# A change to a kernel

A Trainium2 kernel in raw Bass. Each change is traced through the code before it is run; then its result is given, and at the end why.

## The inputs

From the reference program:

~~~python
kernel_name = 'mk_conv_seq_d1_conv_nchw256_r2_a9ddb2'
~~~

The reference program's inputs, by name, type and shape:

~~~text
x: float32 [2, 128, 56, 56]
L0_conv_pos_w: float32 [128, 1, 3, 3]
L0_conv_pos_b: float32 [128]
L0_conv_n1_w: float32 [128]
L0_conv_n1_b: float32 [128]
L0_conv_n2_w: float32 [128]
L0_conv_n2_b: float32 [128]
L0_conv_wq_w: float32 [3, 128, 128]
L0_conv_wq_b: float32 [3, 128]
L0_conv_wk_w: float32 [3, 128, 128]
L0_conv_wk_b: float32 [3, 128]
L0_conv_wv_w: float32 [3, 128, 128]
L0_conv_wv_b: float32 [3, 128]
L0_conv_pj_w: float32 [3, 128, 128]
L0_conv_pj_b: float32 [3, 128]
L0_conv_s1_w: float32 [64, 128]
L0_conv_s1_b: float32 [64]
L0_conv_s2_w: float32 [1, 64]
L0_conv_s2_b: float32 [1]
L0_conv_g_w: float32 [3, 128]
L0_conv_g_b: float32 [3]
L0_conv_pin_w: float32 [512, 128]
L0_conv_dw_w: float32 [3, 3, 1, 512]
L0_conv_pout_w: float32 [128, 256]
~~~

## The kernel

This version passes the check below. Parts that the changes do not touch are left out, as marked.

~~~python
from contextlib import ExitStack
import numpy as np
import concourse.bass as bass
from concourse import mybir
F32 = mybir.dt.float32
BF16 = mybir.dt.bfloat16
U32 = mybir.dt.uint32
ALU = mybir.AluOpType
ACT = mybir.ActivationFunctionType
AX = mybir.AxisListType
ds = bass.ds
C = 128
IMAGES = 2
SIDE = 56
PIX = SIDE * SIDE
HEADS, DH = 8, 16
BLOCK = 8
# ... lines 18 to 21 left out
PAD = WIN // 2
PSIDE = SIDE + 2 * PAD
PPIX = PSIDE * PSIDE
BANDS = SIDE // BLOCK
BAND = BLOCK * SIDE
SUBC = 7
SUB = BLOCK * SUBC
SUBS = SIDE // SUBC
TILE = 2 * SUB
TILES = SUBS // 2
KROWS = BLOCK + WIN - 1
KCOLS = SUBC + WIN - 1
HCOLS = (7, KCOLS - 7)
HKEYS = [n * KROWS for n in HCOLS]
KEYS = max(HKEYS)
KBAND = KROWS * PSIDE
TCOLS = 2 * SUBC + WIN - 1
PAIRS = HEADS // 2
VH = DH + 1
VROW = HEADS * VH
QUAD = 32
KC = 2 * NBLK + 2 * TOPK
SC = PAIRS * KC
TERMS = ((0, 0), (0, 1), (1, 0), (1, 1), (0, 2), (2, 0))
# ... lines 46 to 51 stand in the diff
BIG = 2.0 ** 99
WNAMES = ("wq0", "wq1", "wq2", "wk0", "wk1", "wk2", "wv0", "wv1", "wv2", "pj0", "pj1")
WCOL = {n: C * k for k, n in enumerate(WNAMES)}
# ... lines 55 to 59 left out
V_POSW, V_POSB, V_N1W, V_N1B, V_N2W, V_N2B, V_BQ, V_BK, V_DW, V_S1B, V_S2, V_GW = 0, 9, 10, 11, 12, 13, 14, 17, 20, 56, 57, 58
NV = 61
R_BV, R_GB, R_S2B, NR = 0, 3 * C, 3 * C + 3, 3 * C + 4
CI, CH, CVM, CIO, CM, CD, CG, CE = 0, 128, 136, 204, 205, 208, 336, 464
NC32 = CE + SC
TAPS = [(dy, dx) for dy in (-1, 0, 1) for dx in (-1, 0, 1)]
SIDE_TAPS = [t for t in range(9) if t != 4]
# ... lines 67 to 85 left out
    X, x = np.arange(PSIDE).reshape(-1, 1), np.arange(SIDE).reshape(SUBS, 1, SUBC)
# ... lines 87 to 99 left out
def bc(ap, shape):
    return ap.broadcast_to(shape)
def build(nc, x, wts, vecs, rows, pjb, dwr, c32, cmask, out):
    ctx = ExitStack()
    with ctx:
        def sb(name, shape, dt=F32, stack=ctx):
            return stack.enter_context(nc.sbuf_tensor(name, shape, dt))
        sems = {}
        def sem(name):
            if name not in sems:
                sems[name] = ctx.enter_context(nc.semaphore(name))
            return sems[name]
# ... lines 112 to 114 left out
        v_flat = v_dram.rearrange("i r c v -> i (r c) v")
        PS = ctx.enter_context(nc.psum_tensor("banks", [128, 8, 512], F32))
        W = sb("W", [128, NW])
        vec = sb("vec", [128, NV])
        row = sb("row", [1, NR])
        pjrow = sb("pjrow", [3, C])
        cst = sb("cst", [128, NC32])
        identb = sb("identb", [TILE, TILE], BF16)
        ones = sb("ones", [128, 128])
        meanw = sb("meanw", [128, 128])
        epsc = sb("epsc", [128, 1])
        X = sb("X", [128, IMAGES, PIX])
        G = sb("G", [TILE, IMAGES, BANDS, 12, 4])
        c1 = sb("c1", [128, 8])
        att = ctx.enter_context(ExitStack())
        FP = sb("FP", [128, IMAGES, PSIDE, PSIDE], F32, att)
        XT = sb("XT", [128, IMAGES, PIX], F32, att)
        GB = FP[:].rearrange("p i r c -> p (i r c)")[:, 0:IMAGES * PIX].rearrange("p (i n) -> p i n", i=IMAGES)
        early = ctx.enter_context(ExitStack())
        XH = sb("XH", [128, IMAGES, PIX], BF16, early)
        XL = sb("XL", [128, IMAGES, PIX], BF16, early)
# ... lines 136 to 141 left out
        BV2 = sb("BV2", [124, C], F32, early)
        def xt(img):
            return XT[:, img, :]
        with ExitStack() as s1:
# ... lines 146 to 155 left out
            k1 = sb("k1", [128, TOPK], F32, s1)
            KM = sb("KM", [128, PAIRS, KC], F32, s1)
            bq35 = sb("bq35", [128, 2, 35], F32, s1)
# ... lines 159 to 168 stand in the diff
            cg = sb("cg", [TILE, 3], F32, s1)
            xc = [sb(f"xc{n}", [128, BAND], F32, s1) for n in range(2)]
            sq = [sb(f"sq{n}", [128, BAND], F32, s1) for n in range(2)]
            ls = [sb(f"ls{n}", [4, BAND], F32, s1) for n in range(2)]
            ls2 = [sb(f"ls2{n}", [4, SUBS, 2, SUB], F32, s1) for n in range(2)]
# ... lines 174 to 176 left out
        with ExitStack() as s2:
# ... lines 178 to 180 left out
            MV = [sb(f"MV{n}", [35, TILE], BF16, s2) for n in range(2)]
            PC = [sb(f"PC{n}", [KC, PAIRS * TILE], F32, s2) for n in range(2)]
# ... lines 183 to 187 left out
        with ExitStack() as s3:
            K = [sb(f"K{m}", [128, HEADS * KBAND + 64], BF16, s3) for m in range(IMAGES)]
            Q = [sb(f"Q{m}", [128, HEADS, BAND], BF16, s3) for m in range(IMAGES)]
# ... lines 191 to 195 left out
            OB = [sb(f"OB{n}", [128, 2, BAND], F32, s3) for n in range(2)]
            RD = sb("RD", [128, 2, BAND], F32, s3)
            ON = [sb(f"ON{n}", [128, 2, BAND], F32, s3) for n in range(2)]
            yt = sb("yt", [128, BAND], F32, s3)
            stage = sb("stage", [128, KBAND + BAND], F32, s3)
        att.close()
        with ExitStack() as s4:
# ... lines 203 to 217 stand in the diff
            return vec[0:p, col:col + n]
        LOADS = 6
        block = ctx.enter_context(nc.Block())
        pjobs = [(m, "k", h * KBAND // 2, KBAND // 2) for m in range(IMAGES) for h in range(2 * BANDS)]
        pjobs += [(m, "q", b * BAND, BAND) for m in range(IMAGES) for b in range(BANDS)]
        NPJ = len(pjobs)
        vjobs = [(m, g, min(4, 31 - 4 * g)) for m in range(IMAGES) for g in range(8)]
# ... lines 225 to 230 stand in the diff
        def each_tile(i, last, emit):
            for k in range(CLAG if last else CB):
# ... lines 233 to 299 left out
        def run_window(eng, body):
            body(0, range(-PRE, WB))
            with eng.Fori(1, BANDS - 1) as i:
                body(i, range(0, WB))
            body(BANDS - 1, range(0, WB))
# ... lines 305 to 316 stand in the diff
            t, r = turn_of(i, n, per)
            return per * i + n, t, r
        def kband(i, img):
# ... lines 320 to 343 stand in the diff
                done = sem(f"band_loaded{img}")
                kb, qb = ds(i * KBAND, KBAND), ds(i * BAND, BAND)
                kd = K[img][:, 0:HEADS * KBAND].rearrange("p (h n) -> p h n", h=HEADS)
                for t, (a, b) in enumerate(TERMS):
                    sp.dma_start(kd[DH * t:DH * (t + 1), :, :], k_dram[b, :, img, kb].rearrange("(h d) n -> d h n", h=HEADS)).then_inc(done, 16)
                    sp.dma_start(Q[img][DH * t:DH * (t + 1), :, :], q_dram[a, :, img, qb].rearrange("(h d) n -> d h n", h=HEADS)).then_inc(done, 16)
            def body(i, ks):
                smax = {k: before for k, kind, n, slot, before, last_use in pa_list(i, range(ks.start, ks.stop)) if kind == "S"}
                for k in ks:
# ... lines 353 to 364 left out
                    if k % 2 == 0:
                        s = wjob(i, k // 2 + 2, WB // 2, WTOT // 2)
                        if s is not None:
# ... lines 368 to 372 left out
                            for h in range(2):
                                c0 = SUBC * c + HCOLS[0] * h
                                src = v_dram[img, ds(t * BLOCK, KROWS), c0:c0 + HCOLS[h], :].rearrange("r c v -> c r v")
                                sp.dma_start(Vw[r % 4][0:HKEYS[h], h, :], src).then_inc(sem(f"w_values{r % 4}"), 16)
                    if k % 16 == 0:
                        nj = wjob(i, k // 16 + 1, 2, 2 * BANDS)
                        if nj is not None:
                            prev = wjob(i, k - 1)
                            if prev is not None:
                                sp.wait_ge(sem("w_scores"), prev[0] + 1)
                            load_band(nj[1], nj[2])
            load_band(0, 0)
# ... lines 385 to 391 stand in the diff
                sp.dma_start(out[m, :, b * BAND:(b + 1) * BAND], zo[n % 2][:]).then_inc(sem(f"z_stored{n % 2}"), 16)
            for n in range(2):
                sp.wait_ge(sem(f"z_stored{n}"), 16 * (IMAGES * BANDS // 2))
        @block.gpsimd
        def _(pool):
            g = nc.gpsimd
            g.memset(ones[:], 1.0).then_inc(sem("consts"), 1)
            g.memset(meanw[:], 1.0 / C).then_inc(sem("consts"), 1)
            g.memset(epsc[:], EPS).then_inc(sem("consts"), 1)
# ... lines 401 to 416 stand in the diff
            g.memset(cst35[32:35, :], 1.0).then_inc(sem("c_consts"), 1)
            for n in range(2):
# ... lines 419 to 425 left out
            def w_body(i, ks):
                for k, kind, n, slot, before, last_use in pa_list(i, ks):
                    if kind == "D":
# ... lines 429 to 431 left out
                            pool.wait_ge(sem("w_y"), num - 1)
# ... lines 433 to 449 stand in the diff
            tr = nc.tensor.transpose
# ... lines 451 to 457 stand in the diff
            mm(bank(0, 64, 98), w("s1", 64), blk2, start=True, stop=True).then_inc(sem("p_hid"), 1)
            for m in range(IMAGES):
                last = tr(bank(1, NBLK, C, C * m), blk[:, m, :], ident)
            last.then_inc(sem("p_blkT"), 1)
            pe.wait_ge(sem("hid"), 1)
            mm(bank(0, 1, 98, 128), v(V_S2, 1, 64), hs[:], start=True, stop=True).then_inc(sem("p_score"), 1)
# ... lines 464 to 471 left out
            for m in range(IMAGES):
# ... lines 473 to 476 left out
                for n, name in enumerate(("wv0", "wv1")):
                    mm(bank(1, KC, C, C * n), R[:, m, :], w(name), start=True, stop=False)
                    last = mm(bank(1, KC, C, C * n), ones[0:1, 0:KC], row[0:1, C * n:C * (n + 1)], start=False, stop=True)
# ... lines 480 to 487 left out
            mm(bank(4, 124, C), ones[0:1, 0:124], row[0:1, 2 * C:3 * C], start=True, stop=True)
            mm(bank(4, TILE, 3, 256), n1rep[:], v(V_GW, 3), start=True, stop=False)
# ... lines 490 to 526 stand in the diff
                    for s in range(SUBS):
                        tr(bank(2, TILE, 4, 4 * s), ls2[q % 2][:, s, :, :].rearrange("p a n -> p (a n)"), ident[0:4, 0:4])
# ... lines 529 to 535 stand in the diff
                for k in range(CLAG if tail else CB):
                    a = at(i, k, 0, CB, CT)
                    if a:
# ... lines 539 to 542 left out
                        xs = ds(t * BAND + c * TILE, TILE)
# ... lines 544 to 603 left out
            def w_body(i, ks):
                lst = pa_list(i, ks)
                for k in ks:
# ... lines 607 to 660 left out
                    for _, kind, n, slot, before, last_use in mine:
# ... lines 662 to 668 left out
                        if kind == "Y":
# ... lines 670 to 672 left out
                            for u in range(2):
                                last = mm(PS[:, 2 * slot, 0:BAND], w("pj2", C, C * u), ON[r][:, u, :], start=(u == 0), stop=(u == 1))
                            last.then_inc(sem("w_slot"), 1)
            run_window(pe, w_body)
            pe.wait_ge(sem("w_y"), 2 * BANDS)
            job = 0
# ... lines 679 to 684 stand in the diff
                        last = mm(bank((5, 0)[z % 2], C, BAND), w("pout", C, C * g2), U[g2][:, z % URING, :], start=(g2 == 0), stop=(g2 == 1))
                    last.then_inc(sem("z_proj"), 1)
                q = z - 1
                if 0 <= q < ZB:
                    m, b = divmod(q, BANDS)
                    pe.wait_ge(sem("z_sum"), q + 1)
                    if q >= 2:
                        pe.wait_ge(sem("z_centred"), q - 1)
                    mm(bank((6, 1)[q % 2], C, BAND), meanw[:], X[:, m, b * BAND:(b + 1) * BAND], start=True, stop=True).then_inc(sem("z_mean"), 1)
                q = z - 2
                if 0 <= q < ZB:
                    pe.wait_ge(sem("z_square"), q + 1)
                    if q >= 1:
                        pe.wait_ge(sem("z_std"), q)
                    mm(bank(7, C, BAND), meanw[:], zq[q % 2][:], start=True, stop=True).then_inc(sem("z_var"), 1)
            for u in range(UNITS):
                for m, grp in PINS.get(u, []):
                    for b in range(BANDS):
                        if job >= 2:
                            pe.wait_ge(sem("t_read"), job - 1)
                        mm(bank(job % 2, C, BAND), w("pin", C, C * grp), X[:, m, b * BAND:(b + 1) * BAND], start=True, stop=True).then_inc(sem("t_proj"), 1)
                        job += 1
# ... lines 707 to 722 stand in the diff
            for z in range(ZLAST, ZSTEPS):
                z_step(z)
# ... lines 725 to 760 stand in the diff
            act.wait_ge(sem("g_shifted"), 1)
# ... lines 762 to 810 left out
            def z_step(z):
                q = z - 3
                if 0 <= q < ZB:
                    act.wait_ge(sem("z_scaled"), q + 1)
                    if q >= 2:
                        act.wait_ge(sem(f"z_stored{q % 2}"), 16 * (q // 2))
                    a(zo[q % 2][:], sd[q % 2][:], ACT.Identity, bias=v(V_N2B)).then_inc(sem("z_ready"), 1)
                q = z - 2
                if 0 <= q < ZB:
                    act.wait_ge(sem("z_var"), q + 1)
                    if q >= 2:
                        act.wait_ge(sem("z_ready"), q - 1)
                    a(sd[q % 2][:], PS[:, 7, 0:BAND], ACT.Sqrt, bias=epsc[:]).then_inc(sem("z_std"), 1)
                q = z - 1
                if 0 <= q < ZB:
                    act.wait_ge(sem("z_centred"), q + 1)
                    if q >= 2:
                        act.wait_ge(sem("z_var"), q - 1)
                    a(zq[q % 2][:], zc[q % 2][:], ACT.Square).then_inc(sem("z_square"), 1)
            for u in range(UNITS):
                for m, grp in PINS.get(u, []):
# ... lines 832 to 863 stand in the diff
        def _(dve):
            ve = nc.vector
            chain = [0]
            def link(ins):
# ... lines 868 to 874 stand in the diff
            dve.wait_ge(sem("c1"), 3)
            def tap(t, src, dst, wcol):
                dy, dx = TAPS[t]
                ro, rn = max(0, -dy), SIDE - abs(dy)
                co, cn = max(0, -dx), SIDE - abs(dx)
# ... lines 880 to 890 stand in the diff
                dve.wait_ge(sem("conv_done"), m + 1)
# ... lines 892 to 897 stand in the diff
            link(ve.tensor_scalar(score[:], PS[0:1, 0, 128:128 + 98].rearrange("p (i n) -> p i n", i=IMAGES), row[0:1, R_S2B:R_S2B + 1], None, ALU.add))
            for m in range(IMAGES):
                link(ve.max(top[:, m, :], score[:, m, :]))
# ... lines 901 to 905 left out
            ve.tensor_scalar(gl[:, 0, 0:3], v(V_GW, 3), v(V_N1W), None, ALU.mult).then_inc(sem("c1"), 1)
            ve.memset(gl[:, 1, 3:4], 1.0 / C).then_inc(sem("c1"), 1)
# ... lines 908 to 917 left out
            for m in range(IMAGES):
# ... lines 919 to 940 left out
                for part in range(3):
                    link(ve.tensor_copy(chb[:], cs[:]))
                    dst = ES[m] if part == 2 else ch[part]
                    link(ve.scalar_tensor_tensor(out=dst[:], in0=chb[:], scalar=cst[0:35, CM + part:CM + part + 1], in1=prev, op0=ALU.mult, op1=ALU.add))
                    prev = ch[part][:]
                    if part < 2:
                        link(ve.tensor_tensor(cs[:], cs[:], chb[:], ALU.subtract))
# ... lines 948 to 987 stand in the diff
            dve.wait_ge(sem("g_std"), 1)
            link(ve.reciprocal(gst[:], gst[:]))
            link(ve.tensor_tensor(g3, g3, bc(gst[:].unsqueeze(2), [TILE, NG, 3]), ALU.mult))
            link(ve.tensor_tensor(g3, g3, bc(cg[:].unsqueeze(1), [TILE, NG, 3]), ALU.add))
            link(ve.tensor_reduce(gmx[:], g3, AX.X, ALU.max))
            ve.tensor_tensor(g3, g3, bc(gmx[:].unsqueeze(2), [TILE, NG, 3]), ALU.subtract).then_inc(sem("g_shifted"), 1)
# ... lines 994 to 1060 left out
            def w_body(i, ks):
                lst = pa_list(i, ks)
                for k in ks:
                    mine = [e for e in lst if e[0] == k]
                    def paj(kinds):
                        for _, kind, n, slot, before, last_use in mine:
# ... lines 1067 to 1094 left out
                            if kind == "Y":
# ... lines 1096 to 1100 left out
                                xs = XT[:, r, ds(t * BAND, BAND)].rearrange("p (s r c) -> p s r c", s=SUBS, c=SUBC)
                                dve.wait_ge(sem("w_slot_read"), before + 1)
                                ve.tensor_tensor(o, yt[:].rearrange("p (s r c) -> p s r c", s=SUBS, c=SUBC), xs, ALU.add).then_inc(sem("w_y"), 1)
                    paj("ASDY")
            run_window(dve, w_body)
# ... lines 1106 to 1117 stand in the diff
                dve.wait_ge(sem("x2_read"), 2 * n + 2)
                for grp in range(2):
                    un = U[grp][:, n % URING, :]
                    ve.tensor_tensor(un, AC[ACID[m, grp]][:, b * BAND:(b + 1) * BAND], un, ALU.mult).then_inc(sem("hidden"), 1)
            def z_step(z):
                if z < ZB:
                    m, b = divmod(z, BANDS)
                    dve.wait_ge(sem("z_proj"), z + 1)
                    xs = X[:, m, b * BAND:(b + 1) * BAND]
                    ve.tensor_tensor(xs, PS[:, (5, 0)[z % 2], 0:BAND], xs, ALU.add).then_inc(sem("z_sum"), 1)
                q = z - 2
                if 0 <= q < ZB:
                    dve.wait_ge(sem("z_std"), q + 1)
                    ve.reciprocal(sd[q % 2][:], sd[q % 2][:]).then_inc(sem("z_rstd"), 1)
                    dve.wait_ge(sem("z_rstd"), q + 1)
                    dve.wait_ge(sem("z_centred"), q + 1)
                    ve.scalar_tensor_tensor(out=sd[q % 2][:], in0=zc[q % 2][:], scalar=v(V_N2W), in1=sd[q % 2][:], op0=ALU.mult, op1=ALU.mult).then_inc(sem("z_scaled"), 1)
                q = z - 1
                if 0 <= q < ZB:
                    m, b = divmod(q, BANDS)
                    dve.wait_ge(sem("z_mean"), q + 1)
                    if q >= 2:
# ... lines 1140 to 1146 stand in the diff
                dve.wait_ge(sem("t_full"), BANDS * (q + 1))
                ti = T[grp][:].rearrange("p (r c) -> p r c", c=SIDE)
                ai = AC[ACID[m, grp]][:].rearrange("p (r c) -> p r c", c=SIDE)
                for n, t in enumerate(SIDE_TAPS):
# ... lines 1151 to 1155 left out
                    step = 8 * grp + n
# ... lines 1157 to 1177 left out
    vecs = np.zeros((128, NV), np.float32)
# ... lines 1179 to 1189 left out
    dwr = np.ascontiguousarray(a["dw_w"].reshape(9, 2 * HID)[:, HID:]).reshape(1, 9 * HID)
    c32, cmask = shape_constants()
# ... lines 1192 to 1198 left out
~~~

## The check

Each version is built for the chip and then run in the instruction-level simulator with its race detector on. The run must end, and the outputs must be finite and agree with the reference within bounds. A version can fail by a data race, a semaphore race, a deadlock, NaN or inf, wrong values, a read of memory that it has not written, or a refusal by the build. The simulator fills memory that was never written with NaN and refuses most reads of bytes that still belong to an earlier tile. The race detector takes semaphore waits and drains, with what follows from them, as order. Queue order serves between TensorE's matmuls and transposes, except in the row-tile case below; on another engine it does not order a compute instruction's write after an earlier compute instruction's read, whatever the distance. It also counts as data races, when nothing orders them, two engines on one PSUM bank and 32-partition quadrant, reads included; two matmuls from different row tiles of one tiling mode into one bank and quadrant; and two Pool instructions in which different Q7 cores both read or both write the same 16 partitions, the cores being counted from each operand's start partition. A wait on an engine's compute instruction covers its earlier compute instructions. Most reads of SBUF or PSUM bytes last written under another tensor's name are refused, padding included.

## Change 1, to the kernel above

~~~diff
--- before.py
+++ after.py
@@ -46,6 +46,7 @@
 MASK0 = len(TERMS) * DH
 SHIFT0 = 126
 HID = 2 * C
+RING = 4
 URING = 9
 SCALE = float(DH) ** -0.5
 EPS = 1e-6
@@ -159,10 +160,10 @@
             cs = sb("cs", [35, SC], F32, s1)
             ch = [sb(f"ch{n}", [35, SC], F32, s1) for n in range(3)]
             chb = sb("chb", [35, SC], BF16, s1)
-            pk = [sb(f"pk{n}", [128, 3, 512], BF16, s1) for n in range(2)]
-            pf = [sb(f"pf{n}", [128, 512], F32, s1) for n in range(2)]
-            pr = sb("pr", [128, 512], F32, s1)
-            pq = sb("pq", [128, 512], F32, s1)
+            pk = [sb(f"pk{n}", [128, 3, BAND], BF16, s1) for n in range(RING)]
+            pf = [sb(f"pf{n}", [128, BAND], F32, s1) for n in range(RING)]
+            pr = [sb(f"pr{n}", [128, BAND], F32, s1) for n in range(3)]
+            diag = sb("diag", [128, 9, C], F32, s1)
             vst = [sb(f"vst{n}", [124, 4, VROW], F32, s1) for n in range(2)]
             gl = sb("gl", [128, 2, 4], F32, s1)
             n1rep = sb("n1rep", [128, TILE], F32, s1)
@@ -203,15 +204,12 @@
             T = [sb(f"T{n}", [128, PIX], F32, s4) for n in range(2)]
             AC = [sb(f"AC{n}", [128, PIX], F32, s4) for n in range(3)]
             U = [sb(f"U{n}", [128, URING, BAND], F32, s4) for n in range(2)]
-            YH = sb("YH", [128, IMAGES, SIDE + 2, SIDE + 2], BF16, s4)
-            YL = sb("YL", [128, IMAGES, SIDE + 2, SIDE + 2], BF16, s4)
-            WTH = sb("WTH", [128, 9, HID], BF16, s4)
-            WTL = sb("WTL", [128, 9, HID], BF16, s4)
+            YP = sb("YP", [128, IMAGES, SIDE + 2, SIDE + 2], F32, s4)
+            WT = sb("WT", [128, 9, HID], F32, s4)
             zc = [sb(f"zc{n}", [128, BAND], F32, s4) for n in range(2)]
             zq = [sb(f"zq{n}", [128, BAND], F32, s4) for n in range(2)]
             sd = [sb(f"sd{n}", [128, BAND], F32, s4) for n in range(2)]
             zo = [sb(f"zo{n}", [128, BAND], F32, s4) for n in range(2)]
-        WT = AC[2][:, 0:9 * HID].rearrange("p (t o) -> p t o", t=9)
         def w(name, n=C, off=0):
             return W[:, WCOL[name] + off:WCOL[name] + off + n]
         def v(col, n=1, p=128):
@@ -225,6 +223,10 @@
         NVJ = len(vjobs)
         gjobs = [(m, b) for m in range(IMAGES) for b in range(BANDS)]
         NGJ = len(gjobs)
+        assert NPJ == 3 * NGJ
+        VPLACES = sorted([3 * k + 1 for k in range(NGJ)] + [2, 5])
+        assert len(VPLACES) == NVJ
+        PBANKS = (5, 6, 3)
         CT = IMAGES * BANDS * TILES
         CB = IMAGES * TILES
         CLAG = 5
@@ -305,12 +307,12 @@
             body(BANDS, range(0, 28))
         ZB = IMAGES * BANDS
         UNITS = 2 * ZB
-        PINS = {0: [(0, 0), (0, 1)], 6: [(1, 0)], 15: [(1, 1)]}
+        PINS = {0: [(0, 0), (0, 1)], 5: [(1, 0)], 14: [(1, 1)]}
         ACID = {(0, 0): 0, (0, 1): 1, (1, 0): 2, (1, 1): 0}
-        ZSTEP = {17 + z: z for z in range(BANDS)} | {UNITS - 3 + z: BANDS + z for z in range(3)}
-        ZLAST = BANDS + 3
+        ZSTEP = {15 + z: z for z in range(UNITS - 15)}
+        ZLAST = UNITS - 15
         ZSTEPS = ZB + 3
-        GELUS = {9: 0, 24: 1}
+        GELUS = {8: 0, 21: 1}
         def wjob(i, n, per=WB, total=WTOT):
             if isinstance(i, int) and not 0 <= per * i + n < total:
                 return None
@@ -320,24 +322,27 @@
             return (i, img)
         @block.sync
         def _(sp):
+            sp.dma_start(vec[:], vecs).then_inc(sem("vec_loaded"), 16)
             sp.dma_start(X[:, 0, :], x[0]).then_inc(sem("x0_loaded"), 16)
-            sp.dma_start(vec[:], vecs).then_inc(sem("loaded"), 16)
+            sp.dma_start(cst[:], c32).then_inc(sem("cst_loaded"), 16)
+            sp.dma_start(X[:, 1, :], x[1]).then_inc(sem("x1_loaded"), 16)
             sp.dma_start(W[:], wts).then_inc(sem("loaded"), 16)
-            sp.dma_start(X[:, 1, :], x[1]).then_inc(sem("x1_loaded"), 16)
             sp.dma_start(row[:], rows).then_inc(sem("loaded"), 16)
             sp.dma_start(pjrow[:], pjb).then_inc(sem("loaded"), 16)
-            sp.dma_start(cst[:], c32).then_inc(sem("loaded"), 16)
             for n, (m, which, at0, cols) in enumerate(pjobs):
+                if n in VPLACES:
+                    j = VPLACES.index(n)
+                    vm, g, k = vjobs[j]
+                    sp.wait_ge(sem("v_ready"), j + 1)
+                    dst = v_flat[vm, 496 * g:496 * g + 124 * k, :].rearrange("(t p) v -> p t v", p=124)
+                    sp.dma_start(dst, vst[j % 2][:, 0:k, :]).then_inc(sem(f"v_stored{j % 2}"), 16)
                 sp.wait_ge(sem("parts_ready"), n + 1)
                 dst = (k_dram if which == "k" else q_dram)[:, :, m, at0:at0 + cols]
-                sp.dma_start(dst.rearrange("t c n -> c t n"), pk[n % 2][:, :, 0:cols]).then_inc(sem(f"parts_stored{n % 2}"), 16)
-            for n, (m, g, k) in enumerate(vjobs):
-                sp.wait_ge(sem("v_ready"), n + 1)
-                dst = v_flat[m, 496 * g:496 * g + 124 * k, :].rearrange("(t p) v -> p t v", p=124)
-                sp.dma_start(dst, vst[n % 2][:, 0:k, :]).then_inc(sem(f"v_stored{n % 2}"), 16)
+                sp.dma_start(dst.rearrange("t c n -> c t n"), pk[n % RING][:, :, 0:cols]).then_inc(sem(f"parts_stored{n % RING}"), 16)
             sp.wait_ge(sem("c_added"), CT)
+            for n in range(RING):
+                sp.wait_ge(sem(f"parts_stored{n}"), 16 * len(range(n, NPJ, RING)))
             for n in range(2):
-                sp.wait_ge(sem(f"parts_stored{n}"), 16 * (NPJ // 2))
                 sp.wait_ge(sem(f"v_stored{n}"), 16 * (NVJ // 2))
             sp.dma_start(stage[96:128, :], cmask).then_inc(sem("stage_loaded"), 16)
             def load_band(i, img):
@@ -385,7 +390,7 @@
             sp.wait_ge(sem("stacks"), 4)
             run_window(sp, body)
             sp.wait_ge(sem("w_y"), 2 * BANDS)
-            sp.dma_start(AC[2][:, 0:9 * HID], bc(dwr, [128, 9 * HID])).then_inc(sem("taps_loaded"), 16)
+            sp.dma_start(WT[:].rearrange("p t o -> p (t o)"), bc(dwr, [128, 9 * HID])).then_inc(sem("taps_loaded"), 16)
             for n in range(IMAGES * BANDS):
                 m, b = divmod(n, BANDS)
                 sp.wait_ge(sem("z_ready"), n + 1)
@@ -401,16 +406,29 @@
             for n in range(2):
                 g.memset(vst[n][:], 1.0).then_inc(sem("consts"), 1)
             for m in range(IMAGES):
-                pool.wait_ge(sem("conv_done"), m + 1)
+                if m == 0:
+                    pool.wait_ge(sem("conv_done"), 1)
+                else:
+                    pool.wait_ge(sem("pos_read"), BANDS)
                 mid = slice(PAD, PAD + SIDE)
                 g.tensor_copy(FP[:, m, mid, 0:PAD], bc(FP[:, m, mid, PAD:PAD + 1], [128, SIDE, PAD])).then_inc(sem("sides"), 1)
                 g.tensor_copy(FP[:, m, mid, PAD + SIDE:PSIDE], bc(FP[:, m, mid, PAD + SIDE - 1:PAD + SIDE], [128, SIDE, PAD])).then_inc(sem("sides"), 1)
                 pool.wait_ge(sem("sides"), 2 * m + 2)
                 g.tensor_copy(FP[:, m, 0:PAD, :], bc(FP[:, m, PAD:PAD + 1, :], [128, PAD, PSIDE])).then_inc(sem("padded"), 1)
                 g.tensor_copy(FP[:, m, PAD + SIDE:PSIDE, :], bc(FP[:, m, PAD + SIDE - 1:PAD + SIDE, :], [128, PAD, PSIDE])).then_inc(sem("padded"), 1)
+            for n, (m, which, at0, cols) in enumerate(pjobs):
+                pool.wait_ge(sem("second_part"), n + 1)
+                p = pk[n % RING]
+                g.tensor_tensor(p[:, 2, 0:cols], pr[n % 3][:, 0:cols], p[:, 1, 0:cols], ALU.subtract).then_inc(sem("parts_ready"), 1)
+                if n % 3 == 2:
+                    gm, b = gjobs[n // 3]
+                    pool.wait_ge(sem("high"), gm + 1)
+                    cols = slice(b * BAND, (b + 1) * BAND)
+                    g.tensor_tensor(XL[:, gm, cols], XT[:, gm, cols], XH[:, gm, cols], ALU.subtract).then_inc(sem("split"), 1)
             pool.wait_ge(sem("setup_done"), 2)
+            for n in range(RING):
+                pool.wait_ge(sem(f"parts_stored{n}"), 16 * len(range(n, NPJ, RING)))
             for n in range(2):
-                pool.wait_ge(sem(f"parts_stored{n}"), 16 * (NPJ // 2))
                 pool.wait_ge(sem(f"v_stored{n}"), 16 * (NVJ // 2))
             g.memset(cst35[:], 0.0).then_inc(sem("c_consts0"), 1)
             pool.wait_ge(sem("c_consts0"), 1)
@@ -433,17 +451,11 @@
                         g.tensor_tensor(ON[r][:], OB[r][:], RD[:], ALU.mult).then_inc(sem("w_norm"), 1)
             run_window(pool, w_body)
             pool.wait_ge(sem("w_y"), 2 * BANDS)
-            for y in (YH, YL):
-                g.memset(y[:, :, 0:SIDE + 2:SIDE + 1, :], 0.0).then_inc(sem("y_border"), 1)
-                g.memset(y[:, :, 1:SIDE + 1, 0:SIDE + 2:SIDE + 1], 0.0).then_inc(sem("y_border"), 1)
-            for m in range(IMAGES):
-                for b in range(BANDS):
-                    xs = X[:, m, b * BAND:(b + 1) * BAND].rearrange("p (r c) -> p r c", c=SIDE)
-                    inner = slice(1 + BLOCK * b, 1 + BLOCK * (b + 1)), slice(1, 1 + SIDE)
-                    if m:
-                        g.tensor_copy(YH[:, m, inner[0], inner[1]], xs).then_inc(sem("y_high"), 1)
-                    pool.wait_ge(sem("y_high"), m * BANDS + b + 1)
-                    g.tensor_tensor(YL[:, m, inner[0], inner[1]], xs, YH[:, m, inner[0], inner[1]], ALU.subtract).then_inc(sem("y_low"), 1)
+            g.memset(YP[:, :, 0:SIDE + 2:SIDE + 1, :], 0.0).then_inc(sem("y_border"), 1)
+            g.memset(YP[:, :, 1:SIDE + 1, 0:SIDE + 2:SIDE + 1], 0.0).then_inc(sem("y_border"), 1)
+            for b in range(BANDS):
+                xs = X[:, 1, b * BAND:(b + 1) * BAND].rearrange("p (r c) -> p r c", c=SIDE)
+                g.tensor_copy(YP[:, 1, 1 + BLOCK * b:1 + BLOCK * (b + 1), 1:1 + SIDE], xs).then_inc(sem("y1_padded"), 1)
         @block.tensor
         def _(pe):
             mm = nc.tensor.matmul
@@ -451,7 +463,21 @@
             ident = cst[:, CI:CI + 128]
             def bank(b, p=128, n=512, at0=0):
                 return PS[0:p, b, at0:at0 + n]
-            pe.wait_ge(sem("loaded"), 16 * 5)
+            pe.wait_ge(sem("x1_loaded"), 16)
+            pe.wait_ge(sem("diag"), 9)
+            x1r = X[:, 1, :].rearrange("p (r c) -> p r c", c=SIDE)
+            for b in range(BANDS):
+                if b >= 2:
+                    pe.wait_ge(sem("pos_read"), b - 1)
+                dst = bank(3 + b % 2, C, BAND).rearrange("p (r c) -> p r c", c=SIDE)
+                for t in [4] + SIDE_TAPS:
+                    dy, dx = TAPS[t]
+                    lo, hi = max(BLOCK * b, -dy), min(BLOCK * (b + 1), SIDE - dy)
+                    co, cn = max(0, -dx), SIDE - abs(dx)
+                    last = mm(dst[:, lo - BLOCK * b:hi - BLOCK * b, co:co + cn], diag[:, t, :], x1r[:, lo + dy:hi + dy, co + dx:co + dx + cn],
+                              start=(t == 4), stop=(t == SIDE_TAPS[-1]), skip_group_check=True)
+                last.then_inc(sem("pos_conv"), 1)
+            pe.wait_ge(sem("loaded"), 16 * 3)
             pe.wait_ge(sem("consts"), 5)
             pe.wait_ge(sem("blk_ready"), 1)
             blk2 = blk[:].rearrange("p i n -> p (i n)")
@@ -490,37 +516,40 @@
             mm(bank(4, TILE, 3, 256), ones[0:1, 0:TILE], row[0:1, R_GB:R_GB + 3], start=False, stop=True).then_inc(sem("p_rows"), 1)
             pe.wait_ge(sem("padded"), 4)
             pe.wait_ge(sem("tile_order"), IMAGES * BANDS)
+            pe.wait_ge(sem("rows_read"), 1)
             for n, (m, which, at0, cols) in enumerate(pjobs):
-                if n >= 2:
-                    pe.wait_ge(sem("proj_read"), n - 1)
+                if n >= 3:
+                    pe.wait_ge(sem("proj_read"), n - 2)
                 if which == "k":
                     b, h = divmod(at0 // (KBAND // 2), 2)
                     src = FP[:, m, BLOCK * b:BLOCK * b + KROWS, PSIDE // 2 * h:PSIDE // 2 * (h + 1)].rearrange("p r c -> p c r")
-                    dst = bank(5 + n % 2, C, cols).rearrange("p (c r) -> p c r", r=KROWS)
+                    dst = bank(PBANKS[n % 3], C, cols).rearrange("p (c r) -> p c r", r=KROWS)
                 else:
-                    src, dst = xt(m)[:, at0:at0 + cols], bank(5 + n % 2, C, cols)
+                    src, dst = xt(m)[:, at0:at0 + cols], bank(PBANKS[n % 3], C, cols)
                 mm(dst, w("wk2" if which == "k" else "wq2"), src, start=True, stop=True).then_inc(sem("proj"), 1)
-            for n, (m, g, k) in enumerate(vjobs):
-                if n >= 1:
-                    pe.wait_ge(sem("v_ready"), n)
-                for t in range(k):
-                    pos = FP[:, m, 8 * g + 2 * t:8 * g + 2 * t + 2, :].rearrange("p r c -> p (r c)")
-                    last = mm(bank(7, 124, C, C * t), pos, w("wv2"), start=True, stop=True)
-                last.then_inc(sem("vals"), 1)
-            for n in range(NGJ + 1):
-                if n < NGJ:
-                    m, b = gjobs[n]
-                    if n >= 1:
-                        pe.wait_ge(sem("g_centred"), n)
-                    mm(bank(0, C, BAND), meanw[:], xt(m)[:, b * BAND:(b + 1) * BAND], start=True, stop=True).then_inc(sem("g_mean"), 1)
-                if n >= 1:
-                    q = n - 1
+                if n in VPLACES:
+                    j = VPLACES.index(n)
+                    vm, g, k = vjobs[j]
+                    if j >= 1:
+                        pe.wait_ge(sem("v_ready"), j)
+                    for t in range(k):
+                        pos = FP[:, vm, 8 * g + 2 * t:8 * g + 2 * t + 2, :].rearrange("p r c -> p (r c)")
+                        last = mm(bank(7, 124, C, C * t), pos, w("wv2"), start=True, stop=True)
+                    last.then_inc(sem("vals"), 1)
+                q, step = divmod(n, 3)
+                gm, b = gjobs[q]
+                if step == 0:
+                    if q >= 1:
+                        pe.wait_ge(sem("g_centred"), q)
+                    mm(bank(0, C, BAND), meanw[:], xt(gm)[:, b * BAND:(b + 1) * BAND], start=True, stop=True).then_inc(sem("g_mean"), 1)
+                if step == 1:
                     pe.wait_ge(sem("g_square"), q + 1)
                     pe.wait_ge(sem("g_centred"), q + 1)
                     if q >= 1:
                         pe.wait_ge(sem("g_logits_read"), q)
                     mm(bank(1, 4, BAND), gl[:, 0, :], xc[q % 2][:], start=True, stop=False)
                     mm(bank(1, 4, BAND), gl[:, 1, :], sq[q % 2][:], start=False, stop=True).then_inc(sem("g_logits"), 1)
+                if step == 2:
                     pe.wait_ge(sem("g_logits_read"), q + 1)
                     if q >= 1:
                         pe.wait_ge(sem("g_stored"), q)
@@ -529,7 +558,7 @@
                     for s in range(TILES):
                         last = tr(bank(2, TILE, 4, 32 + 4 * s), ls[q % 2][:, s * TILE:(s + 1) * TILE], ident[0:4, 0:4])
                     last.then_inc(sem("g_byquery"), 1)
-            pe.wait_ge(sem("split"), 2)
+            pe.wait_ge(sem("split"), NGJ)
             pe.wait_ge(sem("c_consts"), 3)
             pe.wait_ge(sem("gates"), 1)
             def c_body(i, tail):
@@ -679,6 +708,8 @@
             def z_step(z):
                 if z < ZB:
                     pe.wait_ge(sem("hidden"), 2 * z + 2)
+                    if z == 1:
+                        pe.wait_ge(sem("t_read"), 2 * IMAGES * BANDS)
                     if z >= 2:
                         pe.wait_ge(sem("z_sum"), z - 1)
                     for g2 in range(2):
@@ -707,16 +738,15 @@
                 n, grp = divmod(u, 2)
                 m, b = divmod(n, BANDS)
                 if u == 0:
-                    pe.wait_ge(sem("taps_split"), 2)
-                    pe.wait_ge(sem("y_border"), 4)
-                pe.wait_ge(sem("y_low"), m * BANDS + min(b + 2, BANDS))
+                    pe.wait_ge(sem("taps"), 1)
+                    pe.wait_ge(sem("y_border"), 2)
+                pe.wait_ge(sem(f"y{m}_padded"), min(b + 2, BANDS))
                 if u >= 3:
                     pe.wait_ge(sem("x2_read"), u - 2)
                 dst = bank(2 + u % 3, C, BAND).rearrange("p (r c) -> p r c", c=SIDE)
                 for t, (dy, dx) in enumerate(TAPS):
-                    for wp, yp in ((WTH, YH), (WTH, YL), (WTL, YH)):
-                        last = mm(dst, wp[:, t, C * grp:C * (grp + 1)], yp[:, m, BLOCK * b + 1 + dy:BLOCK * (b + 1) + 1 + dy, 1 + dx:1 + dx + SIDE],
-                                  start=(t == 0 and yp is YH and wp is WTH), stop=(t == 8 and wp is WTL))
+                    last = mm(dst, WT[:, t, C * grp:C * (grp + 1)], YP[:, m, BLOCK * b + 1 + dy:BLOCK * (b + 1) + 1 + dy, 1 + dx:1 + dx + SIDE],
+                              start=(t == 0), stop=(t == 8))
                 last.then_inc(sem("x2_conv"), 1)
                 if u in ZSTEP:
                     z_step(ZSTEP[u])
@@ -725,36 +755,48 @@
         @block.scalar
         def _(act):
             a = nc.scalar.activation
-            act.wait_ge(sem("loaded"), 16 * 5)
+            act.wait_ge(sem("vec_loaded"), 16)
+            act.wait_ge(sem("cst_loaded"), 16)
+            act.wait_ge(sem("c1"), 1)
+            for t in range(9):
+                a(diag[:, t, :], cst[:, CI:CI + C], ACT.Copy, scale=c1[:, 0:1] if t == 4 else v(V_POSW + t)).then_inc(sem("diag"), 1)
+            def tile_order(m):
+                for b in range(BANDS):
+                    src = FP[:, m, PAD + BLOCK * b:PAD + BLOCK * (b + 1), PAD:PAD + SIDE].rearrange("p r (s c) -> p s r c", c=SUBC)
+                    dst = XT[:, m, b * BAND:(b + 1) * BAND].rearrange("p (s r c) -> p s r c", s=SUBS, c=SUBC)
+                    a(dst, src, ACT.Copy).then_inc(sem("tile_order"), 1)
+            for b in range(BANDS):
+                act.wait_ge(sem("pos_conv"), b + 1)
+                dst = FP[:, 1, PAD + BLOCK * b:PAD + BLOCK * (b + 1), PAD:PAD + SIDE]
+                a(dst, PS[:, 3 + b % 2, 0:BAND].rearrange("p (r c) -> p r c", c=SIDE), ACT.Identity, bias=v(V_POSB)).then_inc(sem("pos_read"), 1)
+                if b == 4:
+                    act.wait_ge(sem("conv_done"), 1)
+                    tile_order(0)
+            act.wait_ge(sem("pos_read"), BANDS)
+            tile_order(1)
             act.wait_ge(sem("p_hid"), 1)
             a(hs[:], PS[0:64, 0, 0:98], ACT.Gelu, bias=v(V_S1B, 1, 64)).then_inc(sem("hid"), 1)
             a(identb[:], cst[0:TILE, CI:CI + TILE], ACT.Copy).then_inc(sem("identb"), 1)
             for m in range(IMAGES):
-                act.wait_ge(sem("conv_done"), m + 1)
-                for b in range(BANDS):
-                    src = FP[:, m, PAD + BLOCK * b:PAD + BLOCK * (b + 1), PAD:PAD + SIDE].rearrange("p r (s c) -> p s r c", c=SUBC)
-                    dst = XT[:, m, b * BAND:(b + 1) * BAND].rearrange("p (s r c) -> p s r c", s=SUBS, c=SUBC)
-                    a(dst, src, ACT.Copy).then_inc(sem("tile_order"), 1)
-            for m in range(IMAGES):
                 act.wait_ge(sem("tile_order"), BANDS * (m + 1))
                 a(XH[:, m, :], xt(m), ACT.Copy).then_inc(sem("high"), 1)
+            act.wait_ge(sem("c1"), 3)
             for n, (m, which, at0, cols) in enumerate(pjobs):
                 act.wait_ge(sem("proj"), n + 1)
-                if n >= 2:
-                    act.wait_ge(sem("parts_ready"), n - 1)
-                    act.wait_ge(sem(f"parts_stored{n % 2}"), 16 * (n // 2))
-                ps = PS[:, 5 + n % 2, 0:cols]
-                if n == 0:
-                    act.wait_ge(sem("c1"), 3)
+                if n >= RING:
+                    act.wait_ge(sem("residual"), n - RING + 1)
+                    act.wait_ge(sem(f"parts_stored{n % RING}"), 16 * (n // RING))
+                ps = PS[:, PBANKS[n % 3], 0:cols]
                 bias = v(V_BK + 2) if which == "k" else c1[:, 2:3]
                 sc = 1.0 if which == "k" else SCALE
-                a(pf[n % 2][:, 0:cols], ps, ACT.Identity, bias=bias, scale=sc).then_inc(sem("proj_full"), 1)
-                a(pk[n % 2][:, 0, 0:cols], ps, ACT.Identity, bias=bias, scale=sc).then_inc(sem("proj_read"), 1)
-            for n in range(NGJ):
-                act.wait_ge(sem("g_centred"), n + 1)
-                if n >= 2:
-                    act.wait_ge(sem("g_logits"), n - 1)
-                a(sq[n % 2][:], xc[n % 2][:], ACT.Square).then_inc(sem("g_square"), 1)
+                a(pf[n % RING][:, 0:cols], ps, ACT.Identity, bias=bias, scale=sc).then_inc(sem("proj_full"), 1)
+                a(pk[n % RING][:, 0, 0:cols], ps, ACT.Identity, bias=bias, scale=sc).then_inc(sem("proj_read"), 1)
+                q, step = divmod(n, 3)
+                if step == 0:
+                    act.wait_ge(sem("g_centred"), q + 1)
+                    if q >= 2:
+                        act.wait_ge(sem("g_logits"), q - 1)
+                    a(sq[q % 2][:], xc[q % 2][:], ACT.Square).then_inc(sem("g_square"), 1)
             act.wait_ge(sem("g_stored"), NGJ)
             g4 = G[:].rearrange("p i b s k -> p (i b s) k")
             a(gst[:], g4[:, :, 3], ACT.Sqrt, bias=epsc[0:TILE, :]).then_inc(sem("g_std"), 1)
@@ -832,32 +874,27 @@
                     ac = AC[ACID[m, grp]]
                     if m == 1:
                         act.wait_ge(sem("conv2"), 1 + grp)
-                    if (m, grp) == (1, 1):
-                        act.wait_ge(sem("hidden"), 2 * BANDS)
                     for b in range(BANDS):
                         act.wait_ge(sem("t_proj"), job + 1)
                         cols = slice(b * BAND, (b + 1) * BAND)
                         a(T[grp][:, cols], PS[:, job % 2, 0:BAND], ACT.Copy).then_inc(sem("t_full"), 1)
-                        if (m, grp) == (1, 0) and b == 0:
-                            act.wait_ge(sem("taps_split"), 2)
+                        if (m, grp) == (1, 1):
+                            act.wait_ge(sem("hidden"), 2 * b + 2)
                         a(ac[:, cols], PS[:, job % 2, 0:BAND], ACT.Copy, scale=v(V_DW + 9 * grp + 4)).then_inc(sem("t_read"), 1)
                         job += 1
-                    if (m, grp) == (0, 0):
-                        act.wait_ge(sem("taps"), 1)
-                        a(WTH[:], WT, ACT.Copy).then_inc(sem("taps_high"), 1)
                 n, grp = divmod(u, 2)
                 act.wait_ge(sem("x2_conv"), u + 1)
                 if n >= URING:
                     act.wait_ge(sem("z_proj"), n - URING + 1)
                 a(U[grp][:, n % URING, :], PS[:, 2 + u % 3, 0:BAND], ACT.Copy).then_inc(sem("x2_read"), 1)
+                if u in ZSTEP:
+                    z_step(ZSTEP[u])
                 if u in GELUS:
                     m = GELUS[u]
                     for grp in range(2):
                         act.wait_ge(sem("conv2"), 2 * m + grp + 1)
                         ac = AC[ACID[m, grp]]
                         a(ac[:], ac[:], ACT.Gelu).then_inc(sem("gelu"), 1)
-                if u in ZSTEP:
-                    z_step(ZSTEP[u])
             for z in range(ZLAST, ZSTEPS):
                 z_step(z)
         @block.vector
@@ -868,7 +905,7 @@
                 chain[0] += 1
                 ins.then_inc(sem("v_chain"), 1)
                 dve.wait_ge(sem("v_chain"), chain[0])
-            dve.wait_ge(sem("loaded"), 16 * 5)
+            dve.wait_ge(sem("vec_loaded"), 16)
             ve.tensor_scalar(c1[:, 0:1], v(V_POSW + 4), 1.0, None, ALU.add).then_inc(sem("c1"), 1)
             ve.memset(gl[:], 0.0).then_inc(sem("c1"), 1)
             ve.tensor_scalar(c1[:, 2:3], v(V_BQ + 2), SCALE, None, ALU.mult).then_inc(sem("c1"), 1)
@@ -880,11 +917,14 @@
                 o = dst(ro, rn, co, cn)
                 return ve.scalar_tensor_tensor(out=o, in0=src(ro + dy, rn, co + dx, cn), scalar=v(wcol + t), in1=o, op0=ALU.mult, op1=ALU.add)
             for m in range(IMAGES):
-                dve.wait_ge(sem(f"x{m}_loaded"), 16)
-                xi = X[:, m, :].rearrange("p (r c) -> p r c", c=SIDE)
                 inner = FP[:, m, PAD:PAD + SIDE, PAD:PAD + SIDE]
-                link(ve.tensor_scalar(inner, xi, c1[:, 0:1], v(V_POSB), ALU.mult, ALU.add))
-                for t in SIDE_TAPS:
+                if m == 0:
+                    dve.wait_ge(sem("x0_loaded"), 16)
+                    xi = X[:, m, :].rearrange("p (r c) -> p r c", c=SIDE)
+                    link(ve.tensor_scalar(inner, xi, c1[:, 0:1], v(V_POSB), ALU.mult, ALU.add))
+                else:
+                    dve.wait_ge(sem("pos_read"), BANDS)
+                for t in SIDE_TAPS if m == 0 else []:
                     link(tap(t, lambda r, rn, c, cn: xi[:, r:r + rn, c:c + cn], lambda r, rn, c, cn: inner[:, r:r + rn, c:c + cn], V_POSW))
                 ve.tensor_reduce(bs1[:, m, :, :], inner.rearrange("p r (b c) -> p r b c", c=BLOCK), AX.X, ALU.add).then_inc(sem("conv_done"), 1)
             for m in range(IMAGES):
@@ -892,6 +932,8 @@
                 src = bs1[:, m, :, :].rearrange("p (y r) b -> p y b r", r=BLOCK)
                 link(ve.tensor_reduce(blk[:, m, :].rearrange("p (y b) -> p y b", b=NBS), src, AX.X, ALU.add))
             ve.tensor_scalar(blk[:], blk[:], 1.0 / BLOCK ** 2, None, ALU.mult).then_inc(sem("blk_ready"), 1)
+            dve.wait_ge(sem("loaded"), 16 * 3)
+            dve.wait_ge(sem("cst_loaded"), 16)
             dve.wait_ge(sem("p_blkT"), 1)
             ve.tensor_copy(blkT[:], PS[0:NBLK, 1, 0:2 * C].rearrange("p (i c) -> p i c", i=IMAGES)).then_inc(sem("blkT"), 1)
             dve.wait_ge(sem("p_score"), 1)
@@ -948,40 +990,46 @@
                 ve.memset(c1[:, 4 + m:5 + m], 0.0).then_inc(sem("attn_ops"), 1)
             dve.wait_ge(sem("p_rows"), 1)
             link(ve.tensor_copy(BV2[:], PS[0:124, 4, 0:C]))
-            link(ve.tensor_copy(cg[:], PS[0:TILE, 4, 256:259]))
-            for m in range(IMAGES):
-                dve.wait_ge(sem("high"), m + 1)
-                ve.tensor_tensor(XL[:, m, :], xt(m), XH[:, m, :], ALU.subtract).then_inc(sem("split"), 1)
-            for n, (m, which, at0, cols) in enumerate(pjobs):
-                dve.wait_ge(sem("proj_read"), n + 1)
-                dve.wait_ge(sem("proj_full"), n + 1)
+            ve.tensor_copy(cg[:], PS[0:TILE, 4, 256:259]).then_inc(sem("rows_read"), 1)
+            for n in range(NPJ + 1):
+                if n < NPJ:
+                    cols = pjobs[n][3]
+                    dve.wait_ge(sem("proj_read"), n + 1)
+                    dve.wait_ge(sem("proj_full"), n + 1)
+                    if n >= 3:
+                        dve.wait_ge(sem("parts_ready"), n - 2)
+                    ve.tensor_tensor(pr[n % 3][:, 0:cols], pf[n % RING][:, 0:cols], pk[n % RING][:, 0, 0:cols], ALU.subtract).then_inc(sem("residual"), 1)
+                    q, step = divmod(n, 3)
+                    gm, b = gjobs[q]
+                    if step == 0:
+                        dve.wait_ge(sem("g_mean"), q + 1)
+                        if q >= 2:
+                            dve.wait_ge(sem("g_logits"), q - 1)
+                        ve.tensor_tensor(xc[q % 2][:], xt(gm)[:, b * BAND:(b + 1) * BAND], PS[:, 0, 0:BAND], ALU.subtract).then_inc(sem("g_centred"), 1)
                 if n >= 1:
-                    dve.wait_ge(sem("parts_ready"), n)
-                p, f = pk[n % 2], pf[n % 2]
-                link(ve.tensor_tensor(pr[:, 0:cols], f[:, 0:cols], p[:, 0, 0:cols], ALU.subtract))
-                link(ve.tensor_copy(p[:, 1, 0:cols], pr[:, 0:cols]))
-                ve.tensor_tensor(p[:, 2, 0:cols], pr[:, 0:cols], p[:, 1, 0:cols], ALU.subtract).then_inc(sem("parts_ready"), 1)
-            for n, (m, g, k) in enumerate(vjobs):
-                dve.wait_ge(sem("vals"), n + 1)
-                if n >= 2:
-                    dve.wait_ge(sem(f"v_stored{n % 2}"), 16 * (n // 2))
-                o = vst[n % 2][:, 0:k, :].rearrange("p t (j d) -> p (t j) d", d=VH)[:, :, 0:DH]
-                i0 = PS[0:124, 7, 0:C * k].rearrange("p (t d) -> p t d", d=DH)
-                for t in range(k):
-                    last = ve.tensor_tensor(o[:, HEADS * t:HEADS * (t + 1), :], i0[:, HEADS * t:HEADS * (t + 1), :],
-                                            BV2[:].rearrange("p (j d) -> p j d", j=HEADS), ALU.add)
-                last.then_inc(sem("v_ready"), 1)
-            for n in range(NGJ):
-                m, b = gjobs[n]
-                dve.wait_ge(sem("g_mean"), n + 1)
-                if n >= 2:
-                    dve.wait_ge(sem("g_logits"), n - 1)
-                ve.tensor_tensor(xc[n % 2][:], xt(m)[:, b * BAND:(b + 1) * BAND], PS[:, 0, 0:BAND], ALU.subtract).then_inc(sem("g_centred"), 1)
-                dve.wait_ge(sem("g_logits"), n + 1)
-                ve.tensor_copy(ls[n % 2][:], PS[0:4, 1, 0:BAND])
-                ve.tensor_copy(ls2[n % 2][:], bc(PS[0:4, 1, 0:BAND].rearrange("p (s n) -> p s n", n=SUB).unsqueeze(2), [4, SUBS, 2, SUB])).then_inc(sem("g_logits_read"), 1)
-                dve.wait_ge(sem("g_byquery"), n + 1)
-                ve.tensor_copy(G[:, m, b, :, :], PS[0:TILE, 2, 0:48].rearrange("p (s k) -> p s k", k=4)).then_inc(sem("g_stored"), 1)
+                    cols = pjobs[n - 1][3]
+                    dve.wait_ge(sem("residual"), n)
+                    ve.tensor_copy(pk[(n - 1) % RING][:, 1, 0:cols], pr[(n - 1) % 3][:, 0:cols]).then_inc(sem("second_part"), 1)
+                if n < NPJ:
+                    if n in VPLACES:
+                        j = VPLACES.index(n)
+                        vm, g, k = vjobs[j]
+                        dve.wait_ge(sem("vals"), j + 1)
+                        if j >= 2:
+                            dve.wait_ge(sem(f"v_stored{j % 2}"), 16 * (j // 2))
+                        o = vst[j % 2][:, 0:k, :].rearrange("p t (j d) -> p (t j) d", d=VH)[:, :, 0:DH]
+                        i0 = PS[0:124, 7, 0:C * k].rearrange("p (t d) -> p t d", d=DH)
+                        for t in range(k):
+                            last = ve.tensor_tensor(o[:, HEADS * t:HEADS * (t + 1), :], i0[:, HEADS * t:HEADS * (t + 1), :],
+                                                    BV2[:].rearrange("p (j d) -> p j d", j=HEADS), ALU.add)
+                        last.then_inc(sem("v_ready"), 1)
+                    if step == 1:
+                        dve.wait_ge(sem("g_logits"), q + 1)
+                        ve.tensor_copy(ls[q % 2][:], PS[0:4, 1, 0:BAND])
+                        ve.tensor_copy(ls2[q % 2][:], bc(PS[0:4, 1, 0:BAND].rearrange("p (s n) -> p s n", n=SUB).unsqueeze(2), [4, SUBS, 2, SUB])).then_inc(sem("g_logits_read"), 1)
+                    if step == 2:
+                        dve.wait_ge(sem("g_byquery"), q + 1)
+                        ve.tensor_copy(G[:, gm, b, :, :], PS[0:TILE, 2, 0:48].rearrange("p (s k) -> p s k", k=4)).then_inc(sem("g_stored"), 1)
             g4 = G[:].rearrange("p i b s k -> p (i b s) k")
             g3 = g4[:, :, 0:3]
             dve.wait_ge(sem("g_stored"), NGJ)
@@ -1106,12 +1154,9 @@
             dve.wait_ge(sem("w_y"), 2 * BANDS)
             for b in range(BANDS):
                 xs = X[:, 0, b * BAND:(b + 1) * BAND].rearrange("p (r c) -> p r c", c=SIDE)
-                ve.tensor_copy(YH[:, 0, 1 + BLOCK * b:1 + BLOCK * (b + 1), 1:1 + SIDE], xs).then_inc(sem("y_high"), 1)
+                ve.tensor_copy(YP[:, 0, 1 + BLOCK * b:1 + BLOCK * (b + 1), 1:1 + SIDE], xs).then_inc(sem("y0_padded"), 1)
             dve.wait_ge(sem("taps_loaded"), 16)
-            ve.tensor_tensor(WT, WT, bc(w("pin", HID, HID).unsqueeze(1), [128, 9, HID]), ALU.mult).then_inc(sem("taps"), 1)
-            dve.wait_ge(sem("taps_high"), 1)
-            dve.wait_ge(sem("taps"), 1)
-            ve.tensor_tensor(WTL[:], WT, WTH[:], ALU.subtract).then_inc(sem("taps_split"), 2)
+            ve.tensor_tensor(WT[:], WT[:], bc(w("pin", HID, HID).unsqueeze(1), [128, 9, HID]), ALU.mult).then_inc(sem("taps"), 1)
             def product(n):
                 m, b = divmod(n, BANDS)
                 dve.wait_ge(sem("gelu"), 2 * m + 2)
@@ -1140,7 +1185,7 @@
                         dve.wait_ge(sem("z_scaled"), q - 1)
                         dve.wait_ge(sem("z_square"), q - 1)
                     ve.tensor_tensor(zc[q % 2][:], X[:, m, b * BAND:(b + 1) * BAND], PS[:, (6, 1)[q % 2], 0:BAND], ALU.subtract).then_inc(sem("z_centred"), 1)
-            PRODUCTS = {0: [0, 1, 2], 1: [3], 3: [4], 5: [5], 7: [6]}
+            PRODUCTS = {0: [0, 1, 2, 3], 4: [4], 7: [5, 6]}
             for q in range(2 * IMAGES):
                 m, grp = divmod(q, 2)
                 dve.wait_ge(sem("t_read"), BANDS * (q + 1))
~~~

### Trace

1. Hunks in order.
 - RING = 4 is added.
 - s1: `pk` and `pf` get four slots of BAND columns, `pr` three, `pq` goes, `diag` is new.
 - s4: YH/YL become F32 `YP`; WTH/WTL and the AC[2] view become `WT`.
 - VPLACES and PBANKS (5,6,3) are added; PINS, ZSTEP, ZLAST and GELUS move.
 - Sync: new load order with `vec_loaded` and `cst_loaded`; V stores interleave with part stores; taps go to WT.
 - Pool: image 1 pads on `pos_read`; it makes the third parts and XL; it fills YP for image 1.
 - PE: position convolution of image 1 in banks 3/4; merged job loop; fp32 tap matmuls.
 - ACT: diag, image 1 evacuation, tile order, merged loop, per-band `hidden` wait.
 - DVE: image 1 taps removed, merged loop, YP for image 0, PRODUCTS.

2. Counts. The V loop and FP give PSIDE 62, so KBAND = 14*62 = 868 and k jobs have 434 columns, q jobs 448; both fit BAND. NPJ = 28+14 = 42 = 3*14. VPLACES has 14+2 = 16 entries and vjobs 2*8 = 16. Both assertions hold.

3. Space. s1 grows: pk 6144 to 10752, pf 4096 to 7168, pr/pq 4096 to 5376, diag 4608, about 13.25 KiB in all. The full total cannot be formed because several allocations are left out. In s4, YP is 2*58*58*4 = 26912 bytes, equal to YH plus YL, and WT is 9216, equal to WTH plus WTL. No growth there.

4. Loads. `loaded` now counts W, row and pjrow: 48, which is `16 * 3`. Does PE read `ident` in cst, or V_S2 in vec, without a wait? It waits `diag` >= 9, and ACT made diag after `vec_loaded` and `cst_loaded`, so both follow. DVE waits for vec first, then `loaded` 48 and `cst_loaded` before the first printed use of row. `c1` >= 1 is met only by DVE's first increment, since that queue is strict FIFO. Closed.

5. Position convolution. At b=0, dy=-1 gives lo=1, hi=8, source rows 0..6; at b=6, dy=1 gives lo=48, hi=55, source rows 49..55. Bounds hold. Tap 4 goes first with start and covers all 448 columns, so later partial taps accumulate. As the Trainium skill's PSUM page states, `first_mm` clears the bank's bits and later writes add where the bit is set; there is one open group per bank. Write b waits `pos_read` >= b-1, so b=2 in bank 3 follows read 0. Does the later bank 4 row matmul meet read 5? PE waits `blk_ready`, which follows DVE's `pos_read` >= 7. It is ordered.

6. FP image 1. ACT writes the interior; Pool, DVE and ACT each wait `pos_read` 7 before reading. Pool then writes pads only, outside the interior DVE reduces and ACT copies. At b=4 ACT waits `conv_done` 1, which needs only X image 0 and DVE; PE may still run b=5 and 6 (needing 4 and 5). No cycle.

7. Ring hazards, at n=0, 4, 41. ACT at n=4 waits residual >= 1 and `parts_stored0` >= 16; at n=41 it waits residual >= 38 and slot 1 >= 160, which is the ten earlier stores 1,5,...,37. DVE at n=3 waits `parts_ready` >= 1 before rewriting pr[0]; that Pool read followed `second_part` 1, which also covers DVE's own copy from pr[0]. Copy n-1 waits residual >= n, closing the same-engine read after write. Pool's pk[:,2] follows ACT's store wait through `proj_read`, DVE and `second_part`. SP's store follows `parts_ready`, which carries all three writers.

8. Banks in the merged loop. Job n rewrites its bank after `proj_read` >= n-2. Is bank 3 free at n=2? `rows_read` is DVE's last setup instruction there, covering DVE's earlier reads, and ACT's bank 3 reads ended before `pos_read` 7. Bank 0 waits `g_centred` q, bank 1 `g_logits_read`, bank 2 `g_stored`, bank 7 `v_ready`. The next phase starts after `split` 14; Pool's last one follows `second_part` 42, hence the last `proj_read`. Ordered.

9. Does the merged loop lock? First trip, n=0: proj 0, g_mean 1; ACT proj_read 1, then needs g_centred 1, which DVE gives after residual 0. n=1: PE does V job 0, waits g_square 1, issues logits; DVE copies part 0, adds V, then waits g_logits 1. n=2: PE waits v_ready 1, then g_logits_read 1; both are issued by DVE at n=1. Middle, n=21: DVE needs parts_ready 19, i.e. Pool job 18, whose second_part was issued in DVE trip 19. Last: trip 42 copies job 41. SP waits v_ready at place n before storing part n, and DVE trip n needs stores only up to n-4. It advances.

10. Dropped links. `cg` loses its link; its later read follows `g_stored` NGJ on the same engine, and a wait on an engine's compute instruction covers its earlier compute instructions. Pool's `cst35` memset over s1 bytes waits all `parts_stored`, which follow Pool's pr reads. XL lies outside s1, and PE reads it after split 14.

11. Tail. PE waits `taps`, `y_border` 2 and `y{m}_padded` min(b+2,7), which covers the lower halo row. Border and interior do not overlap. DVE later overwrites X image 1 in `z_sum`; Pool's copies precede through y1_padded, convolution, x2_read, hidden. AC[0] in (1,1) is rewritten per band after hidden 2b+2, when that product's read is done.

12. Schedule. At u=14 ACT needs hidden up to 14: products 0..6 need x2_read 14 (u=0..13) and gelu 2 (u=8); PRODUCTS puts all of them at steps 0..7, before q=3 waits for t_read 28. z=1 takes bank 0 after t_read 28, given at u=14. z=6 falls at u=21 before that unit's gelu, and z=7 at u=22 after it, the same relative order as 23, 24, 25 before. z=7 at u=22 sees x2_read 23, enough for product 10; z=12 at u=27 needs x2_read 26. U slot n=9 at u=18 needs z_proj 1, issued at u=15. The DVE tail order is left out, so its lead over z is not checkable.

13. Forecast. No fault was found. Riskiest is the four-slot part ring over three engines; `act.wait_ge(sem(f"parts_stored{n % RING}"), 16 * (n // RING))` with the `parts_ready` wait closes it. Remaining doubt lies in the SBUF total and in the unprinted DVE tail against the earlier z steps.

Verdict before the run: it passes the check (chance of passing: 82 in 100).

### Result

The version passed the check.

## Why change 1 passed

A near version failed with a data race:

~~~text
PsumBankConflict: PSUM bank conflict (core 0): PE WRITE(banks) and the earlier Activation READ(banks) both use PSUM bank 0, partitions 0-31, and nothing orders them: the earlier instruction is Activation instruction #712 and engine PE is only synchronized with Activation instructions through #710.
Prior Instruction I-6381 : ACT Activation wait:S[hidden]>=12 out=[dt.float32@AC0_set+2240:[[3136, 128], [1, 448]]] in=[dt.float32@banks_set:[[4096, 128], [1, 448]], 0, dt.float32@vec_set+33:[[61, 128], [1, 1]], 0] func=ActivationFunctionType.Copy  update:S[t_read]++1
[cut]
~~~

From that version to this one:

~~~diff
--- before.py
+++ after.py
@@ -709,4 +709,6 @@
                 if z < ZB:
                     pe.wait_ge(sem("hidden"), 2 * z + 2)
+                    if z == 1:
+                        pe.wait_ge(sem("t_read"), 2 * IMAGES * BANDS)
                     if z >= 2:
                         pe.wait_ge(sem("z_sum"), z - 1)
~~~

The weak place is PSUM bank 0 between the last input projections and `z_step(1)`. `bank((5, 0)[z % 2], C, BAND)` puts z=1 in bank 0, which `bank(job % 2, C, BAND)` also uses. Of the 28 projection jobs, the last one in bank 0 is job 26, band 5 of group (1, 1).

The new `ZSTEP` runs z=1 at u=16. By then PE has waited only for `t_read` >= 26 (at job 27, covering jobs 0 to 25) and `x2_read` >= 14 (ACT's unit 13, ahead of the projections of unit 14). `hidden` >= 4 does not cover ACT's later read either.

The near version lacks only the wait under `if z == 1:`. Its message fits: Activation #712 waits `hidden` >= 12 (2*5+2), writes AC0 at +2240 (5*448) and reads bank 0, while PE is synchronized through #710. The added `t_read` >= 28 covers jobs 26 and 27.

Before the change, z=1 ran at u=18, where `x2_read` >= 16 covered ACT's unit 15, which follows that unit's projections on ACT.

The deciding rule, from the check and the Trainium skill's PSUM page, is that two engines on one bank and quadrant need ordering.

The trace in hindsight. The forecast was right. Step 12 decided it: "z=1 takes bank 0 after t_read 28, given at u=14". It did not show that the other waits miss job 26.

Step 9 is false in "DVE trip n needs stores only up to n-4": the V slot adds a V store, at n-3 for n=4, 5 and 7. At n=7, j=4 waits for V store 2, at place 4; ahead of it SP has only part stores 0 to 3 and V stores 0 and 1, and its own `v_ready` 3 comes from DVE trip 4, so nothing locks.

Step 13 named the part ring as riskiest, while the near version broke at bank 0.

Steps 12 and 13 rest partly on the left-out DVE tail, and step 3 on a total that is not printed. The pass settles the space doubt for the build and the tail's order for the simulator; a chip is not run.

To carry over. When a schedule table moves a step to an earlier unit, recount for each PSUM bank it reuses which reads the remaining waits cover. A wait on a later unit may have protected the bank without naming it.
